# A change to a kernel

A Trainium2 kernel in raw Bass. Each change is traced through the code before it is run; then its result is given, and at the end why.

## The inputs

The reference program's inputs, by name, type and shape:

~~~text
x: float32 [128, 64, 128]
ctx_1024: float32 [128, 64, 128]
L0_attn_Wqkv: float32 [128, 3072]
L0_attn_Wo: float32 [1024, 128]
L0_attn_bo: float32 [128]
L0_xattn_Wq: float32 [128, 128]
L0_xattn_Wk: float32 [128, 128]
L0_xattn_Wv: float32 [128, 128]
L0_xattn_Wo: float32 [128, 128]
L0_ffn_gate_w: float32 [16, 128]
L0_ffn_gate_b: float32 [16]
L0_ffn_We1: float32 [16, 128, 64]
L0_ffn_be1: float32 [16, 64]
L0_ffn_We2: float32 [16, 64, 128]
L0_ffn_be2: float32 [16, 128]
L0_ffn_We3: float32 [16, 128, 64]
L0_ffn_be3: float32 [16, 64]
L0_ffn_ws1: float32 [128, 128]
L0_ffn_bs1: float32 [128]
L0_ffn_ws2: float32 [128, 128]
L0_ffn_bs2: float32 [128]
L0_ffn_ws3: float32 [128, 128]
L0_ffn_bs3: float32 [128]
~~~

## The kernel

This version passes the check below. Parts that the changes do not touch are left out, as marked.

~~~python
import numpy as np
import concourse.bass as bass
from concourse import mybir
from contextlib import ExitStack
def decoder_block(nc, x, ctx_in, Wqkv, Wo_a, bo, Wq, Wk, Wv, Wo_x, gate_w, gate_b,
                  We1, be1, We2, be2, We3, be3, ws1, bs1, ws2, bs2, ws3, bs3, out):
    fp32, bf16 = mybir.dt.float32, mybir.dt.bfloat16
    ALU, ACT, AX = mybir.AluOpType, mybir.ActivationFunctionType, mybir.AxisListType.X
    B, S, D = x.shape
    P = 128
    GB = 16
    GROUPS = B // GB
    TOK = GB * S
    T = TOK // P
    QT = 4
    Q = T // QT
    H, POOL, DH = 16, 8, 64
    HI = H * POOL
    XH, XC = 16, 8
    HALF = XH // 2
    E, EG, EI = 16, 4, 64
    EP = E // 2
    CH = 512
    CHUNKS = TOK // CH
    EPS = 1e-5
    AGENT_SCALE = DH ** -0.5 / (S // POOL)
    X_SCALE = XC ** -0.5
    MASKED = -1e9
    FAR, FARTHER = 1e30, 1e32
# ... lines 30 to 38 left out
    UNITS = CHUNKS * (EP + 1)
    PAIRED = [k for k in range(UNITS) if k % (EP + 1)]
    pair = [k % (EP + 1) - 1 if k % (EP + 1) else EP for k in range(UNITS)]
    RINGS = {"att": (att, 4),
# ... lines 43 to 55 left out
    with ExitStack() as ctx:
        def sb(name, shape, dt=fp32):
            return ctx.enter_context(nc.sbuf_tensor(name, shape, dt))
        def sem(name):
            return ctx.enter_context(nc.semaphore(name))
        KQ = sb("KQ", [P, 8, TOK])
        Kx, Qx = KQ[:, 0:4, :], KQ[:, 4:8, :]
        wqkv = KQ[:, 0:3, :].rearrange("p a n -> p (a n)")
        wT = KQ[:, 3:6, :].rearrange("p a (b n) -> p (a b) n", n=P)
        woa = KQ[:, 6:7, :].rearrange("p a (b n) -> p (a b) n", n=D)
        xw = KQ[:, 7, 0:512].rearrange("p (a n) -> p a n", n=D)
        gw = KQ[0:E, 7, 512:512 + D]
# ... lines 68 to 103 left out
        M = sb("M", [P, 2, GB, HI])
# ... lines 105 to 108 left out
        e2 = sb("e2", [P, Q, QT, HI])
        m2 = sb("m2", [P, QT * H])
        l2 = sb("l2", [P, QT * H])
        r2 = sb("r2", [P, QT * H])
        p1T = sb("p1T", [P, QT, 2, HI])
        p2T = sb("p2T", [P, TOK])
        PXUT = sb("PXUT", [P, 2, GB, HI])
        PX, UT = PXUT[:, 0], PXUT[:, 1]
        U = PX
        ctxT = sb("ctxT", [P, TOK])
        Vb = sb("Vb", [P, T, XH // 2, 2, 2 * XC])
        mx = sb("mx", [P, 4, HALF])
        lx = sb("lx", [P, 4, HALF])
        rx = sb("rx", [P, 4, HALF])
        PR = 2 * QT
        pr = PXUT[:].rearrange("p a b h -> p (a b h)").rearrange("p (k h s) -> p k h s", k=PR, s=S)
        pT = M[:, 0].rearrange("p b h -> p (b h)").rearrange("p (k j q) -> p k j q", k=4, q=P)
        On = sb("On", [P, 2, 2, P])
        TE = T * E
# ... lines 128 to 140 left out
        combsT = sb("combsT", [P, TOK], bf16)
        sil = sb("sil", [P, 2, CH])
        hid = sb("hid", [P, 2, CH])
        hT = sb("hT", [P, 2, CH])
        two = [ctx.enter_context(nc.psum_tensor(f"banks{k}", [P, 1024], fp32)) for k in range(4)]
        banks = [two[k // 2][:, 512 * (k % 2):512 * (k % 2) + 512] for k in range(8)]
        bank = {"att": banks[0:4], "h1": banks[4:5], "h3": banks[5:6], "c": banks[6:7], "y": banks[7:8],
                "pt": banks[4:6], "ol": banks[6:7], "yx": banks[7:8]}
        full = {(r, k): sem(f"{r}{k}_full") for r, (_, n) in RINGS.items() for k in range(n)}
        loaded_w, loaded_m, spread_wo = sem("loaded_w"), sem("loaded_m"), sem("spread_wo")
        const_step, consts, plane_ready = sem("const_step"), sem("consts"), sem("plane_ready")
        setup_ps, setup_cp = sem("setup_ps"), sem("setup_cp")
        x_loaded, c_loaded, xr_ready = sem("x_loaded"), sem("c_loaded"), sem("xr_ready")
        var_ready, rstd_ready, xn_ready, xnT_ready = (
            sem("var_ready"), sem("rstd_ready"), sem("xn_ready"), sem("xnT_ready"))
        var3_ready, rstd3_ready, xn3_ready, xnT3_ready = (
            sem("var3_ready"), sem("rstd3_ready"), sem("xn3_ready"), sem("xnT3_ready"))
        ctxT_ready, Kx_ready, V_ready = sem("ctxT_ready"), sem("Kx_ready"), sem("V_ready")
        pooled_ready, M_ready = sem("pooled_ready"), sem("M_ready")
        d1_ready, d2_ready, e1_ready, e2_ready = sem("d1_ready"), sem("d2_ready"), sem("e1_ready"), sem("e2_ready")
        p2_ready, p1T_ready, p2T_ready = sem("p2_ready"), sem("p1T_ready"), sem("p2T_ready")
        PX_ready, UT_ready, U_ready, attn_added = sem("PX_ready"), sem("UT_ready"), sem("U_ready"), sem("attn_added")
        Qx_ready, mx_ready, dx_ready, pr_ready = sem("Qx_ready"), sem("mx_ready"), sem("dx_ready"), sem("pr_ready")
        rx_ready, pn_ready, pT_ready = sem("rx_ready"), sem("pn_ready"), sem("pT_ready")
        On_ready, xattn_added = sem("On_ready"), sem("xattn_added")
        dg_ready, gex_ready, comb_ready, combT_ready = (
            sem("dg_ready"), sem("gex_ready"), sem("comb_ready"), sem("combT_ready"))
        sil_ready, hid_ready, hT_ready = sem("sil_ready"), sem("hid_ready"), sem("hT_ready")
        out_ready, stored = sem("out_ready"), sem("stored")
        vec_a, vec_e = sem("vec_a"), sem("vec_e")
        LINKS_A, LINKS_E = 44, 31
        read = {"gate": (dg_ready, 1, 0), "combS": (combT_ready, 3, 0), "combT_0": (combT_ready, 3, 1),
# ... lines 173 to 188 left out
        for k in range(UNITS):
            read[f"H1_{k}"] = (sil_ready, UNITS, k)
            if k in PAIRED:
                read |= {f"H3_{k}": (hid_ready, len(PAIRED), PAIRED.index(k)), f"C_{k}": (hT_ready, UNITS, k)}
            else:
                read[f"H3_{k}"] = (hT_ready, UNITS, k)
        block = ctx.enter_context(nc.Block())
        def ps(name):
            return bank[place[name][0]][place[name][1]]
        def wait_free(pe, g, name):
            ring, k, use, _, at = place[name]
            if use:
                signal, per, n = read[RINGS[ring][0][at - RINGS[ring][1]]]
                pe.wait_ge(signal, g * per + n + 1)
            elif ring == "yx":
                pe.wait_ge(out_ready, CHUNKS * g)
            elif ring == "att" and k % 2 == 0:
                pe.wait_ge(pr_ready, 2 * T * g)
        def wait_full(eng, g, name):
            ring, k, use, per, _ = place[name]
            eng.wait_ge(full[ring, k], g * per + use + 1)
        def fulled(name):
            return full[place[name][:2]]
        def run(eng, both):
            both(None, 0)
            with eng.Fori(0, GROUPS - 1) as e:
                both(e, e + 1)
            both(GROUPS - 1, None)
        SETUP = [("T", s) for s in range(3)] + [("W", s) for s in range(6)] + [("X", 0)]
        @block.sync
        def _(sp):
            sp.dma_start(wqkv, Wqkv).then_inc(loaded_w, 16)
            sp.dma_start(woa, Wo_a.rearrange("(b p) d -> p b d", p=P)).then_inc(loaded_w, 16)
            for n, w in enumerate((Wq, Wk, Wv, Wo_x)):
                sp.dma_start(xw[:, n, :], w).then_inc(loaded_w, 16)
            sp.dma_start(gw, gate_w).then_inc(loaded_w, 16)
            sp.dma_start(xin[:], x_v[0]).then_inc(x_loaded, 16)
            sp.dma_start(cin[:], c_v[0]).then_inc(c_loaded, 16)
            sp.dma_start(gb[:], gate_b.partition_broadcast(P)).then_inc(loaded_m, 16)
            sp.dma_start(bo_b[:], bo.partition_broadcast(P)).then_inc(loaded_m, 16)
            for w_sb, we, ws in ((w1, We1, ws1), (w3, We3, ws3)):
                sp.dma_start(w_sb[:, 0:E, :], we.rearrange("e d i -> d e i")).then_inc(loaded_m, 16)
                sp.dma_start(w_sb[:, E:E + 2, :], ws.rearrange("d (e i) -> d e i", i=EI)).then_inc(loaded_m, 16)
            sp.dma_start(w2[:, 0:EP, :], We2.rearrange("(p a) i d -> (a i) p d", a=2)).then_inc(loaded_m, 16)
            sp.dma_start(w2[:, EP, :], ws2).then_inc(loaded_m, 16)
            with nc.allow_non_contiguous_dma("biases, a column each, once"):
                for b_sb, be, bs in ((b1, be1, bs1), (b3, be3, bs3)):
                    sp.dma_start(b_sb[:, 0:EP], be.rearrange("(p a) i -> (a i) p", a=2)).then_inc(loaded_m, 16)
                    sp.dma_start(b_sb[:, EP:EP + 1], bs.rearrange("(p a) -> p a", a=1)).then_inc(loaded_m, 16)
            sp.wait_ge(consts, 1)
            sp.dma_start(b2x[0:E, :], be2).then_inc(loaded_m, 16)
            sp.dma_start(b2x[E:E + 1, :], bs2.rearrange("(a d) -> a d", a=1)).then_inc(loaded_m, 16)
            sp.wait_ge(consts, 3)
            sp.wait_ge(setup_cp, len(SETUP))
            for s in range(2):
                for b in range(2):
                    for gq in range(4):
                        sp.dma_start(woM[32 * gq + 16 * b:32 * gq + 16 * b + 16, s, b, :],
                                     xwT[64 * s + 16 * gq:64 * s + 16 * gq + 16, 3, :]).then_inc(spread_wo, 16)
            with sp.Fori(1, GROUPS) as g:
                sp.wait_ge(xr_ready, g)
                sp.dma_start(xin[:], x_v[bass.ds(g, 1)].rearrange("a p t d -> (a p) t d")).then_inc(x_loaded, 16)
                sp.wait_ge(ctxT_ready, 2 * g)
                sp.dma_start(cin[:], c_v[bass.ds(g, 1)].rearrange("a p t d -> (a p) t d")).then_inc(c_loaded, 16)
        @block.gpsimd
        def _(pool):
            steps = [0]
            def step(ins):
                steps[0] += 1
                ins.then_inc(const_step, 1)
                pool.wait_ge(const_step, steps[0])
            step(nc.gpsimd.memset(b2x[:], 0.0))
            nc.gpsimd.memset(mhalf[:], -0.5).then_inc(consts, 1)
            nc.gpsimd.memset(ident[:], 0.0)
            nc.gpsimd.memset(onehot3[:], 0.0)
            nc.gpsimd.memset(maskb[:], 0.0)
            nc.gpsimd.memset(beats[:], 0.0)
            step(nc.gpsimd.memset(planes[:], X_SCALE))
            step(nc.gpsimd.affine_select(out=ident[:], in_=ident[:], compare_op=ALU.not_equal, fill=1.0, base=0,
                                         pattern=[[-1, P]], channel_multiplier=1))
            nc.gpsimd.tensor_copy(identb[:], ident[:]).then_inc(consts, 1)
            nc.gpsimd.memset(woM[:], 0.0)
            nc.gpsimd.memset(p1T[:], 0.0)
            nc.gpsimd.memset(Vb[:], 0.0)
            nc.gpsimd.memset(xnT[:, TOK:TOK + S], 0.0)
            nc.gpsimd.memset(combs[:], 0.0)
            step(nc.gpsimd.memset(comb[:], 0.0))
            nc.gpsimd.memset(comb[:, :, E:E + 1], 1.0)
            nc.gpsimd.iota(down[:], pattern=[[-1, E]], base=E, channel_multiplier=0,
                           allow_small_or_imprecise_dtypes=True)
            for k in range(3):
                step(nc.gpsimd.affine_select(out=onehot3[:], in_=onehot3[:], compare_op=ALU.not_equal, fill=1.0,
                                             base=-E * k, pattern=[[-1, E]], channel_multiplier=1))
            step(nc.gpsimd.affine_select(out=planes[:], in_=planes[:], compare_op=ALU.is_ge, fill=0.0, base=0,
                                         pattern=[[-XC, 4], [-4 * XC, 4]], channel_multiplier=1))
            step(nc.gpsimd.affine_select(out=planes[:], in_=planes[:], compare_op=ALU.is_ge, fill=0.0, base=XC - 1,
                                         pattern=[[XC, 4], [4 * XC, 4]], channel_multiplier=-1))
            for r in range(2):
                rr = slice(64 * r, 64 * r + 64)
                step(nc.gpsimd.affine_select(out=maskb[rr], in_=maskb[rr], compare_op=ALU.is_ge, fill=MASKED, base=0,
                                             pattern=[[0, HALF], [-1, S]], channel_multiplier=1))
            step(nc.gpsimd.tensor_copy(spread[:].rearrange("r p a i -> r (p a) i"),
                                       onehot3[:].unsqueeze(2).to_broadcast([P, E, EI])))
            nc.gpsimd.memset(mhalf[:], -0.5).then_inc(consts, 1)
            pool.wait_ge(consts, 3)
            pool.wait_ge(setup_cp, len(SETUP))
            nc.gpsimd.memset(Qx, 0.0).then_inc(consts, 1)
            pool.wait_ge(loaded_m, 16 * 14)
            def store(e, c):
                pool.wait_ge(out_ready, CHUNKS * e + c + 1)
                dst = o_v[e] if isinstance(e, int) else o_v[bass.ds(e, 1)].rearrange("a p t d -> (a p) t d")
                pool.dma_start(dst[:, QT * c:QT * c + QT, :], xo[:, QT * c:QT * c + QT, :]).then_inc(stored, 16)
            def both(e, g):
                if g is not None:
                    pool.wait_ge(var_ready, 2 * g + 1)
                    nc.gpsimd.tensor_tensor(rstda[:], va[:], mhalf[:], ALU.pow).then_inc(rstd_ready, 1)
                if e is not None:
                    pool.wait_ge(var3_ready, e + 1)
                    nc.gpsimd.tensor_tensor(rstdb[:], vb[:], mhalf[:], ALU.pow).then_inc(rstd3_ready, 1)
                if g is not None:
                    pool.wait_ge(xn_ready, 2 * g + 1)
                    if e is not None:
                        pool.wait_ge(xattn_added, T * g)
                    nc.gpsimd.tensor_tensor(xr[:], xin[:], bo_b[:].unsqueeze(1).to_broadcast([P, T, D]),
                                            ALU.add).then_inc(xr_ready, 1)
                if e is not None:
                    store(e, 0)
                if g is not None:
                    pool.wait_ge(var_ready, 2 * g + 2)
                    nc.gpsimd.tensor_tensor(rstda[:], va[:], mhalf[:], ALU.pow).then_inc(rstd_ready, 1)
                if e is not None:
                    store(e, 1)
                if g is not None:
                    for k in range(2 * T):
                        pool.wait_ge(rx_ready, 2 * T * g + k + 1)
                        p = pr[:, k % PR]
                        nc.gpsimd.tensor_tensor(p, p, rx[:, k % 4].unsqueeze(2).to_broadcast([P, HALF, S]),
                                                ALU.mult).then_inc(pn_ready, 1)
            run(pool, both)
            pool.wait_ge(stored, 16 * CHUNKS * GROUPS)
        @block.tensor
        def _(pe):
            mm, turn_over = nc.tensor.matmul, nc.tensor.transpose
            pe.wait_ge(consts, 2)
            pe.wait_ge(loaded_w, 16 * 7)
            for n, (kind, s) in enumerate(SETUP):
                dst = two[n % 3]
                if n >= 3:
                    pe.wait_ge(setup_cp, n - 2)
                if kind == "T":
                    for k in range(8):
                        c0 = (8 * s + k) * P
                        last = turn_over(dst[:, P * k:P * k + P], wqkv[:, c0:c0 + P], ident[:])
                elif kind == "W":
                    if s == 0:
                        pe.wait_ge(setup_cp, 3)
                    for k in range(8):
                        h = 8 * (s % 2) + k
                        rr = slice(64 * (h % 2), 64 * (h % 2) + 64)
                        a = (wT[rr, h // 2, :], wT[rr, h // 2, :], wT[rr, 16 + h // 2, :])[s // 2]
                        b = (wT[rr, 8 + h // 2, :], wT[rr, h // 2, :], woa[rr, h // 2, :])[s // 2]
                        c0 = 512 * (h % 2) + P * (k // 2)
                        last = mm(dst[:, c0:c0 + P], a, b, start=True, stop=True)
                else:
                    for k in range(4):
                        turn_over(dst[:, P * k:P * k + P], xw[:, k, :], ident[:])
                    last = turn_over(dst[:, 512:512 + E], gw, ident[0:E, 0:E])
                last.then_inc(setup_ps, 1)
            pe.wait_ge(setup_cp, len(SETUP))
            pe.wait_ge(spread_wo, 16 * 16)
            pe.wait_ge(loaded_m, 16 * 14)
            pe.wait_ge(consts, 4)
            def four(g, name, src, n):
                wait_free(pe, g, name)
                for t in range(4):
                    last = turn_over(ps(name)[:, P * t:P * t + P], src[:, 4 * n + t, :], ident[:])
                last.then_inc(fulled(name), 1)
            def up(e, k):
                for ring, w in (("H1", w1), ("H3", w3)):
                    name = f"{ring}_{k}"
                    wait_free(pe, e, name)
                    mm(ps(name)[:], w[:, 2 * pair[k]:2 * pair[k] + 2, :],
                       xnT3[:, CH * (k // (EP + 1)):CH * (k // (EP + 1)) + CH], start=True,
                       stop=True).then_inc(fulled(name), 1)
            def weight(e, k):
                name = f"C_{k}"
                c = k // (EP + 1)
                wait_free(pe, e, name)
                mm(ps(name)[:], spread[:, pair[k], :, :], combsT[:, CH * c:CH * c + CH], start=True,
                   stop=True).then_inc(fulled(name), 1)
            def down_to(e, k):
                c, n = k // (EP + 1), k % (EP + 1)
                name = f"Y_{c}"
                if n == 0:
                    wait_free(pe, e, name)
                pe.wait_ge(hT_ready, UNITS * e + k + 1)
                for t in range(4):
                    mm(ps(name)[:, P * t:P * t + P], hT[:, k % 2, P * t:P * t + P], w2[:, pair[k], :],
                       start=(n == 0 and t == 0), stop=False, skip_group_check=True)
                if n == EP:
                    pe.wait_ge(combT_ready, 3 * e + 2 + c)
                    for t in range(4):
                        t0 = CH * c + P * t
                        last = mm(ps(name)[:, P * t:P * t + P], combT[:, t0:t0 + P], b2x[:],
                                  start=False, stop=True, skip_group_check=True)
                    last.then_inc(fulled(name), 1)
            def unit(e, k):
                if e is None:
                    return
                up(e, k)
                if k in PAIRED:
                    weight(e, k)
                if k == EP + 1:
                    four(e, "combT_0", comb, 0)
                if k:
                    down_to(e, k - 1)
                if k == EP + 1:
                    four(e, "combT_1", comb, 1)
            def scores_1(g, n):
                name = f"s1_{n}"
                wait_free(pe, g, name)
                if n == 0:
                    pe.wait_ge(M_ready, 8 * g + 4)
                for k in range(4):
                    b = 4 * n + k
                    last = mm(ps(name)[:, P * k:P * k + P], M[:, 0, b, :], xnT[:, S * b:S * b + P],
                              start=True, stop=True)
                last.then_inc(fulled(name), 1)
            def scores_2(g, q):
                name = f"s2_{q}"
                wait_free(pe, g, name)
                if q == 0:
                    pe.wait_ge(M_ready, 8 * g + 8)
                for k in range(8):
                    b, r = 8 * q + k, k % 2
                    last = mm(ps(name)[64 * r:64 * r + 64, P * (k // 2):P * (k // 2) + P],
                              xnT[:, S * b:S * b + S], M[:, 1, b, :], start=True, stop=True)
                last.then_inc(fulled(name), 1)
# ... lines 427 to 440 left out
            def pool_tokens(g, q):
                pe.wait_ge(p1T_ready, 2 * g + q + 1)
                for k in range(2):
                    name = f"PX_{2 * q + k}"
                    wait_free(pe, g, name)
                    for t in range(2):
                        last = mm(ps(name)[:, 256 * t:256 * t + 256], xn[:, 4 * q + 2 * k + t, :],
                                  p1T[:, 2 * k + t, :, :], start=True, stop=True)
                    last.then_inc(fulled(name), 1)
# ... lines 450 to 462 left out
            def turn(g, k):
                name = f"PT_{k}"
                wait_free(pe, g, name)
                pe.wait_ge(pn_ready, 2 * T * g + k + 1)
                src = pr[:, k % PR, :, :].rearrange("p h s -> p (h s)")
                for j in range(4):
                    last = turn_over(ps(name)[:, P * j:P * j + P], src[:, P * j:P * j + P], ident[:])
                last.then_inc(fulled(name), 1)
            def values(g, t):
                name = f"OL_{t}"
                wait_free(pe, g, name)
                for s in range(2):
                    pe.wait_ge(pT_ready, 2 * T * g + 2 * t + s + 1)
                    for gq in range(4):
                        j = 4 * s + gq
                        rr = slice(32 * gq, 32 * gq + 32)
                        p = pT[:, (2 * t + s) % 4, gq, :]
                        last = mm(ps(name)[rr, P * s:P * s + P], Vb[:, t, j, :, :].rearrange("p a c -> p (a c)"),
                                  p, start=True, stop=True, tile_position=(0, 32 * gq))
                last.then_inc(fulled(name), 1)
            def project(g, t):
                name = f"Yx_{t}"
                wait_free(pe, g, name)
                pe.wait_ge(On_ready, T * g + t + 1)
                for s in range(2):
                    for r in range(2):
                        last = mm(ps(name)[64 * r:64 * r + 64, 0:P], On[:, t % 2, s, 64 * r:64 * r + 64],
                                  woM[:, s, r, :], start=(s == 0), stop=(s == 1))
                last.then_inc(fulled(name), 1)
            def values_of(g, n):
                wait_free(pe, g, f"V_{n}")
                for k in range(4):
                    b = 4 * n + k
                    for r in range(2):
                        last = mm(ps(f"V_{n}")[64 * r:64 * r + 64, P * k:P * k + P],
                                  ctxT[:, S * b:S * b + S], xwT[:, 2, :], start=True, stop=True)
                last.then_inc(fulled(f"V_{n}"), 1)
            def keys_of(g, c):
                wait_free(pe, g, f"KT_{c}")
                mm(ps(f"KT_{c}")[:], xwT[:, 1, :], ctxT[:, 512 * c:512 * c + 512], start=True,
                   stop=True).then_inc(fulled(f"KT_{c}"), 1)
            def moments(g, n):
                A = A1 if n < 4 else A2
                wait_free_unless(g, f"M_{n}", "xnT1")
                for k in range(4):
                    last = mm(ps(f"M_{n}")[:, P * k:P * k + P], A[:, 4 * (n % 4) + k, :], pooled[:],
                              start=True, stop=True)
                last.then_inc(fulled(f"M_{n}"), 1)
            def both(e, g):
# ... lines 512 to 570 left out
                if g is not None:
# ... lines 572 to 584 left out
                    for n in range(4):
                        wait_free_unless(g, f"UT_{n}", "PX")
                        for k in range(4):
                            h = 4 * n + k
# ... lines 589 to 593 left out
                    for n in range(4):
                        wait_free_unless(g, f"U_{n}", "UT")
                        for k in range(4):
                            last = turn_over(ps(f"U_{n}")[:, P * k:P * k + P], UT[:, 4 * n + k, :], ident[:])
# ... lines 598 to 601 left out
                    for q in range(Q):
                        wait_free_unless(g, f"Ya_{q}", "U")
                        for k in range(8):
                            b, r = 8 * q + k, k % 2
                            last = mm(ps(f"Ya_{q}")[64 * r:64 * r + 64, P * (k // 2):P * (k // 2) + P],
                                      p2T[:, S * b:S * b + S], U[:, b, :], start=True, stop=True)
                        last.then_inc(fulled(f"Ya_{q}"), 1)
                else:
                    for k in range(4, 11):
                        unit(e, k)
# ... lines 612 to 618 left out
                if g is not None:
                    for c in range(2):
                        wait_free(pe, g, f"QT_{c}")
                        pe.wait_ge(xnT_ready, 4 * g + 3 + c)
                        mm(ps(f"QT_{c}")[:], xwT[:, 0, :], xnT[:, 512 * c:512 * c + 512], start=True,
                           stop=True).then_inc(fulled(f"QT_{c}"), 1)
                unit(e, 17)
                if e is not None:
                    down_to(e, 17)
                if g is not None:
                    pe.wait_ge(Kx_ready, 2 * g + 2)
                    pe.wait_ge(V_ready, 4 * g + 4)
                    pe.wait_ge(Qx_ready, 2 * g + 2)
                    for k in range(4):
                        scores(g, k)
                    for t in range(T):
                        for k in (2 * t, 2 * t + 1):
                            if t:
                                turn(g, k - 2)
# ... lines 638 to 643 left out
                    project(g, T - 2)
            def wait_free_unless(g, name, waited):
                before = att[place[name][4] - 4]
                if not before.startswith(waited + "_"):
                    wait_free(pe, g, name)
            run(pe, both)
        @block.scalar
        def _(act):
            cp = nc.scalar.copy
            for n, (kind, s) in enumerate(SETUP):
                act.wait_ge(setup_ps, n + 1)
                src = two[n % 3][:].rearrange("p (k d) -> p k d", d=P)
                if kind == "T":
                    cp(wT[:, 8 * s:8 * s + 8, :], src).then_inc(setup_cp, 1)
                elif kind == "W":
                    dst = (A1, A2, Wvo)[s // 2]
                    cp(dst[:, 8 * (s % 2):8 * (s % 2) + 8, :].rearrange("p (k r) d -> p r k d", r=2),
                       src.rearrange("p (r k) d -> p r k d", r=2)).then_inc(setup_cp, 1)
                else:
                    cp(xwT[:], src[:, 0:4, :])
                    cp(gwT[:], two[n % 3][:, 512:512 + E]).then_inc(setup_cp, 1)
            act.wait_ge(consts, 4)
            act.wait_ge(plane_ready, 1)
            act.wait_ge(loaded_m, 16 * 14)
            def moved(g, name, dst, ready, src=None):
                wait_full(act, g, name)
                cp(dst, ps(name)[:] if src is None else src).then_inc(ready, 1)
            def silu(e, k):
                if e is None:
                    return
                wait_full(act, e, f"H1_{k}")
                nc.scalar.activation(sil[:, k % 2, :], ps(f"H1_{k}")[:], ACT.Silu,
                                     bias=b1[:, pair[k]:pair[k] + 1]).then_inc(sil_ready, 1)
            def probs_moved(g, q):
                wait_full(act, g, f"p1T_{q}")
                src = ps(f"p1T_{q}")[:].rearrange("p (t h) -> p t h", h=HI)
                cp(p1T[0:64, :, 0, :], src[0:64])
                cp(p1T[64:128, :, 1, :], src[64:128]).then_inc(p1T_ready, 1)
                moved(g, f"p2T_{q}", p2T[:, 512 * q:512 * q + 512], p2T_ready)
            def PX_moved(g, q):
                for n in (2 * q, 2 * q + 1):
                    moved(g, f"PX_{n}", PX[:, 4 * n:4 * n + 4, :], PX_ready,
                          ps(f"PX_{n}")[:].rearrange("p (b h) -> p b h", h=HI))
            def K_moved(g, n):
                wait_full(act, g, f"KT_{n}")
                for j in range(4):
                    last = nc.scalar.activation(Kx[:, j, 512 * n:512 * n + 512], ps(f"KT_{n}")[:], ACT.Copy,
                                                scale=plane[:, j:j + 1])
                last.then_inc(Kx_ready, 1)
            def V_moved(g, n):
                wait_full(act, g, f"V_{n}")
                src = ps(f"V_{n}")[:].rearrange("p (t a j r c) -> p t a j r c", t=2, a=2, r=2, c=XC)
                for r in range(2):
                    rr = slice(64 * r, 64 * r + 64)
                    for t in range(2):
                        last = cp(Vb[rr, 2 * n + t, :, :, XC * r:XC * r + XC],
                                  src[rr, t, :, :, r, :].rearrange("p a j c -> p j a c"))
                last.then_inc(V_ready, 1)
            def M_moved(g, n):
                h0 = POOL * 4 * (n % 4)
                moved(g, f"M_{n}", M[:, n // 4, :, h0:h0 + 4 * POOL].rearrange("p b (h i) -> p h b i", i=POOL),
                      M_ready, ps(f"M_{n}")[:].rearrange("p (h b i) -> p h b i", b=GB, i=POOL))
            def PT_moved(g, t):
                for k in (2 * t, 2 * t + 1):
                    moved(g, f"PT_{k}", pT[:, k % 4], pT_ready, ps(f"PT_{k}")[:].rearrange("p (j q) -> p j q", q=P))
            def O_moved(g, t):
                moved(g, f"OL_{t}", On[:, t % 2].rearrange("p s q -> p (s q)"), On_ready, ps(f"OL_{t}")[:, 0:2 * P])
            def Q_moved(g, n):
                wait_full(act, g, f"QT_{n}")
                for q in range(4):
                    rr = slice(32 * q, 32 * q + 32)
                    last = cp(Qx[rr, q, 512 * n:512 * n + 512], ps(f"QT_{n}")[rr, :])
                last.then_inc(Qx_ready, 1)
            def both(e, g):
# ... lines 718 to 740 left out
                if e is not None:
                    act.wait_ge(dg_ready, e + 1)
                    nc.scalar.activation(gex[:], ga[:], ACT.Exp).then_inc(gex_ready, 1)
                if g is not None:
# ... lines 745 to 754 left out
                if g is not None:
                    for q in range(Q):
                        act.wait_ge(d1_ready, 4 * g + 2 * q + 2)
                        nc.scalar.activation(e1[:, q], e1[:, q], ACT.Exp, scale=AGENT_SCALE).then_inc(e1_ready, 1)
                        act.wait_ge(d2_ready, 2 * g + q + 1)
                        nc.scalar.activation(e2[:, q], e2[:, q], ACT.Exp, scale=AGENT_SCALE).then_inc(e2_ready, 1)
                silu(e, 5)
# ... lines 762 to 771 left out
                if g is not None:
                    for n in range(4):
                        h0 = POOL * 4 * n
                        moved(g, f"UT_{n}", UT[:, :, h0:h0 + 4 * POOL].rearrange("p b (h i) -> p h b i", i=POOL),
                              UT_ready, ps(f"UT_{n}")[:].rearrange("p (h b i) -> p h b i", b=GB, i=POOL))
                silu(e, 9)
                if e is not None:
                    for n in range(2):
                        moved(e, f"combT_{n}", combT[:, 512 * n:512 * n + 512], combT_ready)
                for k in range(10, 16):
                    silu(e, k)
                if g is not None:
                    for n in range(2):
                        moved(g, f"xnT2_{n}", xnT[:, 512 * n:512 * n + 512], xnT_ready)
                silu(e, 16)
                if g is not None:
                    Q_moved(g, 0)
                silu(e, 17)
                if g is not None:
                    Q_moved(g, 1)
                    for t in range(T + 1):
                        if t < T:
                            act.wait_ge(mx_ready, T * g + t + 1)
                            for h in range(HALF):
                                last = nc.scalar.activation(pr[:, 2 * t % PR, h, :], ps(f"S_{2 * t}")[:, S * h:S * h + S],
                                                            ACT.Exp, bias=mx[:, 2 * t % 4, h:h + 1])
                            last.then_inc(pr_ready, 1)
                            act.wait_ge(dx_ready, T * g + t + 1)
                            p = pr[:, (2 * t + 1) % PR]
                            nc.scalar.activation(p, p, ACT.Exp).then_inc(pr_ready, 1)
                        if t >= 2:
                            O_moved(g, t - 2)
                        if 1 <= t < T:
                            PT_moved(g, t - 1)
            run(act, both)
        @block.vector
        def _(dve):
            V = nc.vector
            dve.wait_ge(consts, 3)
            V.tensor_reduce(plane[:], planes[:], AX, ALU.add).then_inc(plane_ready, 1)
            dve.wait_ge(loaded_m, 16 * 14)
            links = {"a": 0, "e": 0}
            def link(ins, g, kind="a"):
                links[kind] += 1
                signal, per = (vec_a, LINKS_A) if kind == "a" else (vec_e, LINKS_E)
                ins.then_inc(signal, 1)
                dve.wait_ge(signal, per * g + links[kind])
            def norm(g, kind, src, var):
                mean, mean2, diff, diff2, sqd, sqd2, ve, _ = norms[kind]
                for t in range(T):
                    last = V.bn_stats(stats[kind][:, t, :], src[:, t, :])
                link(last, g, kind)
                even, odd = stats[kind][:, :, 0:3], stats[kind][:, :, 3:6]
# ... lines 825 to 830 left out
                V.scalar_tensor_tensor(ve[:], diff2[:], 0.25, sqd2[:], ALU.mult, ALU.add).then_inc(var, 1)
            def apply(kind, src, dst, rstd_r, count, ready):
                mean, rstd = norms[kind][0], norms[kind][7]
                dve.wait_ge(rstd_r, count)
                for t in range(T):
                    last = V.tensor_scalar(dst[:, t, :], src[:, t, :], mean[:, t:t + 1], rstd[:, t:t + 1],
                                           ALU.subtract, ALU.mult)
                last.then_inc(ready, 1)
            def gate_shift(e):
                wait_full(dve, e, "gate")
                lg = ps("gate")[:, 0:T * E].rearrange("p (t e) -> p t e", e=E)
                link(V.tensor_reduce(g1[:], lg, AX, ALU.max), e, "e")
                V.tensor_tensor(ga[:], lg, g1[:].unsqueeze(2).to_broadcast([P, T, E]),
                                ALU.subtract).then_inc(dg_ready, 1)
            def gate(e):
                def link_e(ins):
                    link(ins, e, "e")
                te = [P, T, E]
                dve.wait_ge(gex_ready, e + 1)
                link_e(V.tensor_reduce(g3[:], gex[:], AX, ALU.add))
                link_e(V.reciprocal(g2[:], g3[:]))
# ... lines 852 to 889 left out
            def hidden(e, k):
                if e is None:
                    return
                wait_full(dve, e, f"H3_{k}")
                dve.wait_ge(sil_ready, UNITS * e + k + 1)
                p = pair[k]
                if k not in PAIRED:
                    V.scalar_tensor_tensor(hT[:, k % 2, :], ps(f"H3_{k}")[:], b3[:, p:p + 1],
                                           sil[:, k % 2, :], ALU.add, ALU.mult).then_inc(hT_ready, 1)
                    return
                V.scalar_tensor_tensor(hid[:, k % 2, :], ps(f"H3_{k}")[:], b3[:, p:p + 1],
                                       sil[:, k % 2, :], ALU.add, ALU.mult).then_inc(hid_ready, 1)
                dve.wait_ge(hid_ready, len(PAIRED) * e + PAIRED.index(k) + 1)
                wait_full(dve, e, f"C_{k}")
                V.tensor_tensor(hT[:, k % 2, :], hid[:, k % 2, :], ps(f"C_{k}")[:], ALU.mult).then_inc(hT_ready, 1)
            def result(e, c):
                if e is None:
                    return
                wait_full(dve, e, f"Y_{c}")
                V.tensor_tensor(xo[:, 4 * c:4 * c + 4, :], xe[:, 4 * c:4 * c + 4, :],
                                ps(f"Y_{c}")[:].rearrange("p (t d) -> p t d", d=D), ALU.add).then_inc(out_ready, 1)
            def soften(g, q):
                for n in (2 * q, 2 * q + 1):
                    wait_full(dve, g, f"s1_{n}")
                    s1 = ps(f"s1_{n}")[:].rearrange("p (b s) -> p b s", s=P)[:, :, 0:S]
                    link(V.tensor_reduce(m1[:, n], s1, AX, ALU.max), g)
                    V.tensor_tensor(e1[:, q, 4 * (n % 2):4 * (n % 2) + 4], s1,
                                    m1[:, n].unsqueeze(2).to_broadcast([P, 4, S]), ALU.subtract).then_inc(d1_ready, 1)
                wait_full(dve, g, f"s2_{q}")
                s2 = ps(f"s2_{q}")[:].rearrange("p (k i) -> p k i", i=POOL)
                link(V.tensor_reduce(m2[:], s2, AX, ALU.max), g)
                V.tensor_tensor(e2[:, q].rearrange("p t (h i) -> p (t h) i", i=POOL), s2,
                                m2[:].unsqueeze(2).to_broadcast([P, QT * H, POOL]), ALU.subtract).then_inc(d2_ready, 1)
            def normalise_2(g, q):
                dve.wait_ge(e2_ready, 2 * g + q + 1)
                e2v = e2[:, q].rearrange("p t (h i) -> p (t h) i", i=POOL)
                link(V.tensor_reduce(l2[:], e2v, AX, ALU.add), g)
                link(V.reciprocal(r2[:], l2[:]), g)
                V.tensor_tensor(e2v, e2v, r2[:].unsqueeze(2).to_broadcast([P, QT * H, POOL]),
                                ALU.mult).then_inc(p2_ready, 1)
            def sums_1(g, q):
                dve.wait_ge(e1_ready, 2 * g + q + 1)
                link(V.tensor_reduce(l1[:], e1[:, q], AX, ALU.add), g)
                link(V.reciprocal(r1[:, 8 * q:8 * q + 8], l1[:]), g)
            def maxima(g, t):
                for k in (2 * t, 2 * t + 1):
                    wait_full(dve, g, f"S_{k}")
                    sv = ps(f"S_{k}")[:].rearrange("p (h s) -> p h s", s=S)
                    if k % 2 == 0:
                        V.tensor_reduce(mx[:, k % 4], sv, AX, ALU.max, negate=True).then_inc(mx_ready, 1)
                    else:
                        link(V.tensor_reduce(mx[:, k % 4], sv, AX, ALU.max), g)
                        V.tensor_tensor(pr[:, k % PR], sv, mx[:, k % 4].unsqueeze(2).to_broadcast([P, HALF, S]),
                                        ALU.subtract).then_inc(dx_ready, 1)
            def inverses(g, t):
                for k in (2 * t, 2 * t + 1):
                    dve.wait_ge(pr_ready, 2 * T * g + k + 1)
                    link(V.tensor_reduce(lx[:, k % 4], pr[:, k % PR], AX, ALU.add), g)
                    V.reciprocal(rx[:, k % 4], lx[:, k % 4]).then_inc(rx_ready, 1)
            def add_x(g, t):
                wait_full(dve, g, f"Yx_{t}")
                V.tensor_tensor(xe[:, t, :], xr[:, t, :], ps(f"Yx_{t}")[:, 0:P], ALU.add).then_inc(xattn_added, 1)
            def both(e, g):
# ... lines 953 to 955 left out
                if g is not None:
                    dve.wait_ge(x_loaded, 16 * g + 16)
                    norm(g, "a", xin, var_ready)
                if e is not None:
# ... lines 960 to 962 left out
                if e is not None:
                    add_x(e, T - 1)
                    dve.wait_ge(xattn_added, T * e + T)
                    norm(e, "e", xe, var3_ready)
                if g is not None:
                    dve.wait_ge(xnT_ready, 4 * g + 2)
                    V.tensor_reduce(pooled[:], xnT[:, 0:TOK].rearrange("p (k s) -> p k s", s=S // POOL), AX,
                                    ALU.add).then_inc(pooled_ready, 1)
# ... lines 971 to 978 left out
                if g is not None:
# ... lines 980 to 990 left out
                    for n in range(4):
                        wait_full(dve, g, f"U_{n}")
                        V.tensor_tensor(U[:, 4 * n:4 * n + 4, :], ps(f"U_{n}")[:].rearrange("p (b d) -> p b d", d=D),
                                        r1[:, 4 * n:4 * n + 4].unsqueeze(2).to_broadcast([P, 4, D]),
                                        ALU.mult).then_inc(U_ready, 1)
                    hidden(e, 10)
                    dve.wait_ge(xr_ready, g + 1)
                    for q in range(Q):
                        wait_full(dve, g, f"Ya_{q}")
                        V.tensor_tensor(xr[:, 4 * q:4 * q + 4, :], xr[:, 4 * q:4 * q + 4, :],
                                        ps(f"Ya_{q}")[:].rearrange("p (t d) -> p t d", d=D),
                                        ALU.add).then_inc(attn_added, 1)
                    dve.wait_ge(attn_added, 2 * g + 2)
                    norm(g, "a", xr, var_ready)
                    hidden(e, 11)
                    apply("a", xr, xn, rstd_ready, 2 * g + 2, xn_ready)
                else:
                    for k in range(4, 10):
                        hidden(e, k)
                    result(e, 0)
                    for k in range(10, 12):
                        hidden(e, k)
                for k in range(12, 18):
                    hidden(e, k)
                result(e, 1)
                if g is not None:
                    for t in range(T + 1):
                        if t >= 4:
                            add_x(g, t - 4)
                        if t < T:
                            maxima(g, t)
                        if t:
                            inverses(g, t - 1)
                    assert links["a"] == LINKS_A, links
                if e is not None:
                    dve.wait_ge(stored, 16 * CHUNKS * (e + 1))
                    assert links["e"] == LINKS_E, links
            run(dve, both)
_INS = ['x', 'ctx_1024', 'L0_attn_Wqkv', 'L0_attn_Wo', 'L0_attn_bo', 'L0_xattn_Wq', 'L0_xattn_Wk', 'L0_xattn_Wv',
        'L0_xattn_Wo', 'L0_ffn_gate_w', 'L0_ffn_gate_b', 'L0_ffn_We1', 'L0_ffn_be1', 'L0_ffn_We2', 'L0_ffn_be2',
        'L0_ffn_We3', 'L0_ffn_be3', 'L0_ffn_ws1', 'L0_ffn_bs1', 'L0_ffn_ws2', 'L0_ffn_bs2', 'L0_ffn_ws3', 'L0_ffn_bs3']
def kernel(**inputs):
# ... lines 1033 to 1036 left out
    for name in _INS:
        a = np.ascontiguousarray(inputs[name])
        arrays[f"in_{name}"] = a
        args.append(nc.dram_tensor(f"in_{name}", a.shape, mybir.dt.from_np(a.dtype), kind="ExternalInput").ap())
    out = nc.dram_tensor("out_x", arrays["in_x"].shape, mybir.dt.float32, kind="ExternalOutput").ap()
# ... lines 1042 to 1045 left out
~~~

## The check

Each version is built for the chip and then run in the instruction-level simulator with its race detector on. The run must end, and the outputs must be finite and agree with the reference within bounds. A version can fail by a data race, a semaphore race, a deadlock, NaN or inf, wrong values, a read of memory that it has not written, or a refusal by the build. The simulator fills memory that was never written with NaN and refuses most reads of bytes that still belong to an earlier tile. The race detector takes semaphore waits and drains, with what follows from them, as order. Queue order serves between TensorE's matmuls and transposes, except in the row-tile case below; on another engine it does not order a compute instruction's write after an earlier compute instruction's read, whatever the distance. It also counts as data races, when nothing orders them, two engines on one PSUM bank and 32-partition quadrant, reads included; two matmuls from different row tiles of one tiling mode into one bank and quadrant; and two Pool instructions in which different Q7 cores both read or both write the same 16 partitions, the cores being counted from each operand's start partition. A wait on an engine's compute instruction covers its earlier compute instructions. Most reads of SBUF or PSUM bytes last written under another tensor's name are refused, padding included.

## Change 1, to the kernel above

~~~diff
--- before.py
+++ after.py
@@ -115,6 +115,8 @@
         PXUT = sb("PXUT", [P, 2, GB, HI])
         PX, UT = PXUT[:, 0], PXUT[:, 1]
         U = PX
+        diag_q, diag_k = [X.rearrange("p b h -> p (b h)").rearrange("p (a c) -> p a c", c=2 * D) for X in (PX, UT)]
+        diag_o = M[:, 0].rearrange("p b h -> p (b h)").rearrange("p (a c) -> p a c", c=2 * D)
         ctxT = sb("ctxT", [P, TOK])
         Vb = sb("Vb", [P, T, XH // 2, 2, 2 * XC])
         mx = sb("mx", [P, 4, HALF])
@@ -147,7 +149,8 @@
         bank = {"att": banks[0:4], "h1": banks[4:5], "h3": banks[5:6], "c": banks[6:7], "y": banks[7:8],
                 "pt": banks[4:6], "ol": banks[6:7], "yx": banks[7:8]}
         full = {(r, k): sem(f"{r}{k}_full") for r, (_, n) in RINGS.items() for k in range(n)}
-        loaded_w, loaded_m, spread_wo = sem("loaded_w"), sem("loaded_m"), sem("spread_wo")
+        loaded_q, loaded_x, loaded_w, loaded_m = sem("loaded_q"), sem("loaded_x"), sem("loaded_w"), sem("loaded_m")
+        diag_cleared, diag_ready, spread_wo = sem("diag_cleared"), sem("diag_ready"), sem("spread_wo")
         const_step, consts, plane_ready = sem("const_step"), sem("consts"), sem("plane_ready")
         setup_ps, setup_cp = sem("setup_ps"), sem("setup_cp")
         x_loaded, c_loaded, xr_ready = sem("x_loaded"), sem("c_loaded"), sem("xr_ready")
@@ -214,14 +217,12 @@
             with eng.Fori(0, GROUPS - 1) as e:
                 both(e, e + 1)
             both(GROUPS - 1, None)
-        SETUP = [("T", s) for s in range(3)] + [("W", s) for s in range(6)] + [("X", 0)]
+        SETUP = [("T", 0), ("X", 0), ("T", 1), ("T", 2)] + [("W", s) for s in range(6)]
         @block.sync
         def _(sp):
-            sp.dma_start(wqkv, Wqkv).then_inc(loaded_w, 16)
+            for s in range(3):
+                sp.dma_start(wqkv[:, 1024 * s:1024 * s + 1024], Wqkv[:, 1024 * s:1024 * s + 1024]).then_inc(loaded_q, 16)
             sp.dma_start(woa, Wo_a.rearrange("(b p) d -> p b d", p=P)).then_inc(loaded_w, 16)
-            for n, w in enumerate((Wq, Wk, Wv, Wo_x)):
-                sp.dma_start(xw[:, n, :], w).then_inc(loaded_w, 16)
-            sp.dma_start(gw, gate_w).then_inc(loaded_w, 16)
             sp.dma_start(xin[:], x_v[0]).then_inc(x_loaded, 16)
             sp.dma_start(cin[:], c_v[0]).then_inc(c_loaded, 16)
             sp.dma_start(gb[:], gate_b.partition_broadcast(P)).then_inc(loaded_m, 16)
@@ -239,7 +240,7 @@
             sp.dma_start(b2x[0:E, :], be2).then_inc(loaded_m, 16)
             sp.dma_start(b2x[E:E + 1, :], bs2.rearrange("(a d) -> a d", a=1)).then_inc(loaded_m, 16)
             sp.wait_ge(consts, 3)
-            sp.wait_ge(setup_cp, len(SETUP))
+            sp.wait_ge(setup_cp, 2)
             for s in range(2):
                 for b in range(2):
                     for gq in range(4):
@@ -291,9 +292,6 @@
                                        onehot3[:].unsqueeze(2).to_broadcast([P, E, EI])))
             nc.gpsimd.memset(mhalf[:], -0.5).then_inc(consts, 1)
             pool.wait_ge(consts, 3)
-            pool.wait_ge(setup_cp, len(SETUP))
-            nc.gpsimd.memset(Qx, 0.0).then_inc(consts, 1)
-            pool.wait_ge(loaded_m, 16 * 14)
             def store(e, c):
                 pool.wait_ge(out_ready, CHUNKS * e + c + 1)
                 dst = o_v[e] if isinstance(e, int) else o_v[bass.ds(e, 1)].rearrange("a p t d -> (a p) t d")
@@ -309,8 +307,13 @@
                     pool.wait_ge(xn_ready, 2 * g + 1)
                     if e is not None:
                         pool.wait_ge(xattn_added, T * g)
+                    else:
+                        pool.wait_ge(loaded_m, 16 * 14)
                     nc.gpsimd.tensor_tensor(xr[:], xin[:], bo_b[:].unsqueeze(1).to_broadcast([P, T, D]),
                                             ALU.add).then_inc(xr_ready, 1)
+                    if e is None:
+                        pool.wait_ge(setup_cp, len(SETUP))
+                        nc.gpsimd.memset(Qx, 0.0).then_inc(consts, 1)
                 if e is not None:
                     store(e, 0)
                 if g is not None:
@@ -330,34 +333,33 @@
         def _(pe):
             mm, turn_over = nc.tensor.matmul, nc.tensor.transpose
             pe.wait_ge(consts, 2)
-            pe.wait_ge(loaded_w, 16 * 7)
             for n, (kind, s) in enumerate(SETUP):
                 dst = two[n % 3]
                 if n >= 3:
                     pe.wait_ge(setup_cp, n - 2)
                 if kind == "T":
+                    pe.wait_ge(loaded_q, 16 * s + 16)
                     for k in range(8):
                         c0 = (8 * s + k) * P
                         last = turn_over(dst[:, P * k:P * k + P], wqkv[:, c0:c0 + P], ident[:])
                 elif kind == "W":
                     if s == 0:
-                        pe.wait_ge(setup_cp, 3)
-                    for k in range(8):
-                        h = 8 * (s % 2) + k
-                        rr = slice(64 * (h % 2), 64 * (h % 2) + 64)
-                        a = (wT[rr, h // 2, :], wT[rr, h // 2, :], wT[rr, 16 + h // 2, :])[s // 2]
-                        b = (wT[rr, 8 + h // 2, :], wT[rr, h // 2, :], woa[rr, h // 2, :])[s // 2]
-                        c0 = 512 * (h % 2) + P * (k // 2)
-                        last = mm(dst[:, c0:c0 + P], a, b, start=True, stop=True)
+                        pe.wait_ge(setup_cp, 4)
+                    if s == 4:
+                        pe.wait_ge(diag_ready, 2)
+                    for k in range(4):
+                        h2 = 4 * (s % 2) + k
+                        a = wT[:, (0, 0, 16)[s // 2] + h2, :]
+                        b = (diag_k, diag_q, diag_o)[s // 2][:, h2, :]
+                        last = mm(dst[:, 256 * k:256 * k + 256], a, b, start=True, stop=True)
                 else:
+                    pe.wait_ge(loaded_x, 16 * 5)
                     for k in range(4):
                         turn_over(dst[:, P * k:P * k + P], xw[:, k, :], ident[:])
                     last = turn_over(dst[:, 512:512 + E], gw, ident[0:E, 0:E])
                 last.then_inc(setup_ps, 1)
             pe.wait_ge(setup_cp, len(SETUP))
-            pe.wait_ge(spread_wo, 16 * 16)
-            pe.wait_ge(loaded_m, 16 * 14)
-            pe.wait_ge(consts, 4)
+            pe.wait_ge(consts, 3)
             def four(g, name, src, n):
                 wait_free(pe, g, name)
                 for t in range(4):
@@ -625,6 +627,9 @@
                 unit(e, 17)
                 if e is not None:
                     down_to(e, 17)
+                if e is None:
+                    pe.wait_ge(spread_wo, 16 * 16)
+                    pe.wait_ge(loaded_m, 16 * 14)
                 if g is not None:
                     pe.wait_ge(Kx_ready, 2 * g + 2)
                     pe.wait_ge(V_ready, 4 * g + 4)
@@ -650,21 +655,30 @@
         @block.scalar
         def _(act):
             cp = nc.scalar.copy
+            for n, w in enumerate((Wq, Wk, Wv, Wo_x)):
+                act.dma_start(xw[:, n, :], w).then_inc(loaded_x, 16)
+            act.dma_start(gw, gate_w).then_inc(loaded_x, 16)
             for n, (kind, s) in enumerate(SETUP):
                 act.wait_ge(setup_ps, n + 1)
                 src = two[n % 3][:].rearrange("p (k d) -> p k d", d=P)
                 if kind == "T":
-                    cp(wT[:, 8 * s:8 * s + 8, :], src).then_inc(setup_cp, 1)
+                    if s < 2:
+                        diag = (diag_q, diag_k)[s]
+                        if s == 0:
+                            act.wait_ge(diag_cleared, 1)
+                        for r in range(2):
+                            rr = slice(64 * r, 64 * r + 64)
+                            last = cp(diag[rr, :, P * r:P * r + P], src[rr])
+                    if s != 1:
+                        last = cp(wT[:, 8 * s:8 * s + 8, :], src)
+                    last.then_inc(setup_cp, 1)
                 elif kind == "W":
                     dst = (A1, A2, Wvo)[s // 2]
-                    cp(dst[:, 8 * (s % 2):8 * (s % 2) + 8, :].rearrange("p (k r) d -> p r k d", r=2),
-                       src.rearrange("p (r k) d -> p r k d", r=2)).then_inc(setup_cp, 1)
+                    cp(dst[:, 8 * (s % 2):8 * (s % 2) + 8, :], src).then_inc(setup_cp, 1)
                 else:
                     cp(xwT[:], src[:, 0:4, :])
                     cp(gwT[:], two[n % 3][:, 512:512 + E]).then_inc(setup_cp, 1)
-            act.wait_ge(consts, 4)
             act.wait_ge(plane_ready, 1)
-            act.wait_ge(loaded_m, 16 * 14)
             def moved(g, name, dst, ready, src=None):
                 wait_full(act, g, name)
                 cp(dst, ps(name)[:] if src is None else src).then_inc(ready, 1)
@@ -784,6 +798,9 @@
                     for n in range(2):
                         moved(g, f"xnT2_{n}", xnT[:, 512 * n:512 * n + 512], xnT_ready)
                 silu(e, 16)
+                if e is None:
+                    act.wait_ge(consts, 4)
+                    act.wait_ge(loaded_m, 16 * 14)
                 if g is not None:
                     Q_moved(g, 0)
                 silu(e, 17)
@@ -807,9 +824,15 @@
         @block.vector
         def _(dve):
             V = nc.vector
+            V.memset(PXUT[:], 0.0)
+            V.memset(diag_o, 0.0).then_inc(diag_cleared, 1)
+            dve.wait_ge(loaded_w, 16)
+            dve.wait_ge(diag_cleared, 1)
+            for r in range(2):
+                rr = slice(64 * r, 64 * r + 64)
+                V.tensor_copy(diag_o[rr, :, P * r:P * r + P], woa[rr]).then_inc(diag_ready, 1)
             dve.wait_ge(consts, 3)
             V.tensor_reduce(plane[:], planes[:], AX, ALU.add).then_inc(plane_ready, 1)
-            dve.wait_ge(loaded_m, 16 * 14)
             links = {"a": 0, "e": 0}
             def link(ins, g, kind="a"):
                 links[kind] += 1
@@ -1013,6 +1036,8 @@
                 for k in range(12, 18):
                     hidden(e, k)
                 result(e, 1)
+                if e is None:
+                    dve.wait_ge(loaded_m, 16 * 14)
                 if g is not None:
                     for t in range(T + 1):
                         if t >= 4:
~~~

### Trace

1. The diff, hunk by hunk.
   - `diag_q, diag_k` view PX and UT as [P, 8, 256]; `diag_o` views `M[:, 0]` the same way.
   - Semaphores `loaded_q`, `loaded_x`, `diag_cleared`, `diag_ready` are added.
   - `SETUP` becomes T0, X, T1, T2, W0..W5.
   - SP loads `wqkv` in three pieces on `loaded_q`, leaves only `woa` on `loaded_w`, and spreads `woM` after `setup_cp` 2.
   - Pool moves the `Qx` memset after group 0's `xr` add.
   - PE waits per piece on `loaded_q`; the W matmuls take K = 128 and N = 256; waits on `spread_wo` and `loaded_m` move down, and `consts` 4 becomes 3.
   - ACT issues the `xw` and `gw` loads, copies diagonal blocks, and moves its waits on `consts` 4 and `loaded_m` down.
   - DVE clears PXUT and `diag_o`, copies `woa` into `diag_o`, and moves its `loaded_m` wait down.

2. Views. GB * HI = 16 * 128 = 2048 elements, so a = 8 and c = 256. `woa` is one plane of 1024, that is [P, 8, 128]. `diag_o[rr, :, P * r:P * r + P]` is [64, 8, 128] and `woa[rr]` matches. All are fp32 in SBUF, starting at partition 0 or 64, and the names are still KQ, PXUT and M.

3. Clearing order. DVE runs `V.memset(PXUT[:], 0.0)`, then `V.memset(diag_o, 0.0).then_inc(diag_cleared, 1)`. ACT waits for `diag_cleared` 1 before its first diagonal copy, and a wait on an engine's instruction covers the earlier ones, so PXUT is ordered. DVE waits on the same value before writing over `diag_o`. No half of a diagonal block is left unwritten.

4. SETUP slots. n = 0 is T0 in `two[0]`, n = 1 X in `two[1]`, n = 2 T1 in `two[2]`. At n = 3, T2 returns to `two[0]` after `setup_cp` 1, which T0's last copy raises. W0 at n = 4 uses `two[1]`, waiting for 2 and then 4. W5 at n = 9 uses `two[0]`, waiting for 7, which is n = 6, the previous use. PE and ACT never hold one bank together.

5. W values. For W0, k = 0, `a = wT[:, 0, :]` holds two heads, 64 rows each, and `diag_k[:, 0, :]` holds head 0's keys in rows 0:64, columns 0:128 and head 1's in rows 64:128, columns 128:256. The product's two halves are the two heads' old products. Column 256k + 128r is slice 2k + r, so the plain copy into `dst[:, 8 * (s % 2):...]` gives head 8(s % 2) + 2k + r, the old result. W2 pairs q with `diag_q`, W4 pairs `wT[:, 16 + h2]` with `diag_o`; both match the removed `a` and `b`.
   - Two N = 256 matmuls share a bank, each alone with `start=True`. The Trainium skill's PSUM page says the flag clears bits, not data, over the bank, and nothing accumulates here.
   - Is `wT[:, 8:16]`, no longer written, still read? No printed W line picks it: the offsets are 0, 0 and 16.

6. First reads of the inputs. X waits `pe.wait_ge(loaded_x, 16 * 5)`: four `xw` DMAs plus `gw`, all five, so that wait is the full total. DVE waits `loaded_w` 16 with one DMA on it. What of `loaded_q`? SP issues, with no wait between them:
   `sp.dma_start(wqkv[:, 1024 * s:1024 * s + 1024], ...).then_inc(loaded_q, 16)` for s = 0, 1, 2.
   PE waits `pe.wait_ge(loaded_q, 16 * s + 16)`, that is 16, 32, 48, before T0, T1, T2.

7. Is the value 16 proof of piece 0? The three DMAs are in flight together on one semaphore, and each adds 16 as sixteen +1 steps from separate engines. The Trainium skill's DMA page says that completion is not FIFO per issuing engine, and that with two DMAs in flight on one semaphore a wait for 16(k+1) can pass before DMA k has landed.
   Example: twelve engines finish piece 0 and four of them also finish piece 1. `loaded_q` reads 16, yet four engines' share of piece 0 is missing and T0 transposes it. The same applies at 32. Only 48 is unambiguous.
   Does the wait on `consts` 2 help? It is raised by Pool, which waits on no DMA by then, so it orders nothing. Issue on one SP queue is no order of completion either. The waits at 16 and 32 can each be met by different increments.

8. Could the old code have the same form? It waited for `16 * 7` on `loaded_w`, the total of its seven DMAs, and `loaded_m` is waited for only at 14, also its total. `x_loaded` gets a new DMA only after `xr_ready`. The intermediate thresholds are new with this change.

9. Reuse of KQ. `nc.gpsimd.memset(Qx, 0.0)` waits `setup_cp` 10. DVE's reads of `woa` precede `diag_ready` 2, which PE waits for before W4, which precedes `setup_cp` 10. PE's reads of `xw`, `gw` and `wT` also precede it. ACT's Kx writes follow its wait on `setup_ps` 10. `diag_o` and PXUT are rewritten only after those same waits, so this reuse is ordered.

10. Moved waits. ACT writes `p1T` and `Vb` before its `consts` 4 wait, but `plane_ready` comes from DVE after `consts` 3, which covers Pool's memsets. `Q_moved` follows `consts` 4, and PE's `scores` wait for `Qx_ready` 2, so the zeros are covered. Pool waits for `loaded_m` before reading `bo_b`. In group 0 with e None, `silu`, `hidden` and `unit` return at once, so the weights and biases are not read there; parts of `both` and `gate` are left out and cannot be examined. `spread_wo` is waited for before `project`, and SP's spread waits for `setup_cp` 2, which is X's second copy into `gwT` after `xwT`.

11. Deadlock? Pool's `Qx` memset needs `setup_cp` 10, which needs PE, ACT, DVE's `diag_ready` and `consts` 2, all earlier. ACT's wait on `consts` 4 comes late and Pool reaches it without waiting for anything ACT does after that point. No cycle is seen in the printed lines.

12. Weighing. The diagonal arithmetic, the banks and the KQ reuse hold. The fault is `pe.wait_ge(loaded_q, 16 * s + 16)` for s = 0 and 1, with three unordered DMAs on `loaded_q`. It sits at the first PE instruction group and exists on every schedule. The read of `wqkv` that it lets through would also be a data race, but the ambiguous wait is met first. The forecast is a semaphore race.

Verdict before the run: it fails with a semaphore race (chance of passing: 9 in 100).

### Result

The version failed with a semaphore race.

~~~text
SemaphoreRace: PE (I-323) waits for semaphore $112 loaded_q >= 16, which can be met by SP (I-52) (incremented it to 16) and also by SP (I-54) (incremented it to 48): on hardware the wait may pass after either.
~~~

## Trying a fix

Steps 6 and 7 found it. The message's PE wait `loaded_q >= 16` is T0's, on $112; SP's I-52, reaching 16, is piece 0's load, and I-54, reaching 48, is piece 2's. Each piece needs its own semaphore; one wait for 48 would undo the piecewise start.

~~~diff
--- before.py
+++ after.py
@@ -150,5 +150,6 @@
                 "pt": banks[4:6], "ol": banks[6:7], "yx": banks[7:8]}
         full = {(r, k): sem(f"{r}{k}_full") for r, (_, n) in RINGS.items() for k in range(n)}
-        loaded_q, loaded_x, loaded_w, loaded_m = sem("loaded_q"), sem("loaded_x"), sem("loaded_w"), sem("loaded_m")
+        loaded_q = [sem(f"loaded_q{s}") for s in range(3)]
+        loaded_x, loaded_w, loaded_m = sem("loaded_x"), sem("loaded_w"), sem("loaded_m")
         diag_cleared, diag_ready, spread_wo = sem("diag_cleared"), sem("diag_ready"), sem("spread_wo")
         const_step, consts, plane_ready = sem("const_step"), sem("consts"), sem("plane_ready")
@@ -222,5 +223,5 @@
         def _(sp):
             for s in range(3):
-                sp.dma_start(wqkv[:, 1024 * s:1024 * s + 1024], Wqkv[:, 1024 * s:1024 * s + 1024]).then_inc(loaded_q, 16)
+                sp.dma_start(wqkv[:, 1024 * s:1024 * s + 1024], Wqkv[:, 1024 * s:1024 * s + 1024]).then_inc(loaded_q[s], 16)
             sp.dma_start(woa, Wo_a.rearrange("(b p) d -> p b d", p=P)).then_inc(loaded_w, 16)
             sp.dma_start(xin[:], x_v[0]).then_inc(x_loaded, 16)
@@ -339,5 +340,5 @@
                     pe.wait_ge(setup_cp, n - 2)
                 if kind == "T":
-                    pe.wait_ge(loaded_q, 16 * s + 16)
+                    pe.wait_ge(loaded_q[s], 16)
                     for k in range(8):
                         c0 = (8 * s + k) * P
~~~

Each `loaded_q[s]` receives 16 from one DMA only, so a wait for 16 proves that piece whole, and T0, T1 and T2 read only their own pieces. `loaded_x`, `loaded_w`, `loaded_m` and `spread_wo` are waited for only at their totals. Two more semaphores are a small risk. The first fault may have hidden another in the diagonal blocks, the moved waits or the left-out lines, but the printed orders hold, so a pass is likely. Chance of passing: 80 in 100.

The patched version passed the check.

The run confirms that the race on `loaded_q` is gone and that no second fault was hidden behind it in the simulator; the patched version was not run on a chip. The patch cures the fault: the three loads stay in flight together, and each transpose group still starts on its own piece. It gives up only two more semaphores. All three edits were needed together.

## Why change 1 failed

The Trainium skill's DMA page decides the case: each load's 16 is made of separate increments, completion is not FIFO per issuing engine, and a part-way wait on a semaphore shared by loads in flight can pass before the earlier one has landed. Before the change, one total, `16 * 7` on `loaded_w`, protected these reads. By the same page a chip could be harmed: T0 could transpose parts of `wqkv` not yet loaded (not run).

The trace in hindsight. The forecast was right, by the right cause. Step 7 decided it, and step 8 rightly placed the part-way waits in this change. In step 9, "`nc.gpsimd.memset(Qx, 0.0)` waits `setup_cp` 10" and "ACT's Kx writes follow its wait on `setup_ps` 10" hold on the printed lines, while "`diag_o` and PXUT are rewritten only after those same waits" was stated without naming the writers in `both`, parts of which are left out. The pass of the patched version agrees with steps 4, 5, 9, 10 and 11 as far as the simulator goes. Steps 10 and 11 rested partly on left-out lines.

To carry over. When several DMAs share one semaphore and a consumer waits part-way, check that every increment the wait does not count is ordered after the wait, or after the increments that it counts, for example because the later DMA is issued only then. Otherwise wait only for the full total, or give each DMA its own semaphore.
